# A change to a kernel

A Trainium2 kernel in Tile. Each change is traced through the code before it is run; then its result is given, and at the end why.

## The kernel

This version passes the check below. Parts that the changes do not touch are left out, as marked.

~~~python
import math
from contextlib import ExitStack, nullcontext
import concourse.bass as bass
import concourse.tile as tile
from concourse import mybir
from concourse.bass import IndirectOffsetOnAxis
from concourse.masks import make_identity
from concourse._compat import with_exitstack
F32 = mybir.dt.float32
I32 = mybir.dt.int32
AF = mybir.ActivationFunctionType
OP = mybir.AluOpType
AX = mybir.AxisListType
PSUM = bass.MemoryType.PSUM
DRAM = bass.MemoryType.DRAM
P = 128
D = 256
TD = 32
GH = 4
DK = (D - TD) // GH
PROJ = D - 2 * TD
# ... lines 22 to 31 left out
KC = 4 * CAP
VC = KC + PROJ
QC = VC + PROJ
ROW = QC + DK
WC = ROW - KC
TAILH = PROJ - 3 * DK
# ... lines 38 to 40 left out
KEEP = PROJ + 2 * TD
# ... lines 42 to 46 left out
def bc(ap, axis, n):
    u = ap.unsqueeze(axis)
    shape = list(u.shape)
    shape[axis] = n
    return u.to_broadcast(shape)
def slots_of_blocks(N, E, NB):
    mean = E / N - 1.0
# ... lines 54 to 56 left out
    slots = []
    for i in range(NB):
        f = min(1.0 - (NB - 1 - i) * P / N, 1.0)
        f += 3.0 * math.sqrt(f * (1.0 - f) / N)
        k, c = 0, p[0]
        while k < CAP - 1 and c < f:
            k += 1
            c += p[k]
        slots.append(min(k + 1, CAP))
    slots[-1] = CAP
    return slots
@with_exitstack
def gnn_mix_moe_kernel(ctx: ExitStack, tc: tile.TileContext, a, out):
    nc = tc.nc
    N = a["x"].shape[0]
    E = a["src"].shape[0]
    T = a["L0_gnn_Wk"].shape[0]
# ... lines 74 to 80 stand in the diff
    rows = [P] * FULL + ([TAIL] if TAIL else [])
    NTR = len(rows)
    FC = F // P
    INV_SQRT_DK = 1.0 / math.sqrt(DK)
    slots = slots_of_blocks(N, E, NT)
    JS = (N - T) // P + T
    dram = ctx.enter_context(tc.tile_pool(name="dram", bufs=1, space=DRAM))
    table = dram.tile([NP + (2 + JS) * P, ROW], F32, name="table")
    xkeep = dram.tile([NP, D], F32, name="xkeep")
    JT = (2 * N - NE) // P + NE
    DZ = D + 2
    zbuf = dram.tile([(JT + 2) * P, DZ], F32, name="zbuf")
# ... lines 93 to 98 stand in the diff
    gbuf = dram.tile([T, 2 * DZ], F32, name="gbuf")
    recs = dram.tile([P * EW + LIST, 4], F32, name="recs")
    ends = dram.tile([P * LR, ET], F32, name="ends")
    order = dram.tile([NP, 4], F32, name="order")
    kept = [dram.tile([P, EDGE * c], F32, name=f"kept{i}") for i, c in enumerate(slots)]
    merged = [dram.tile([NP + P, SROW], F32, name=f"merged{d}") for d in range(2)]
    const = ctx.enter_context(tc.tile_pool(name="const", bufs=1))
    ident = const.tile([P, P], F32, name="ident")
    make_identity(nc, ident)
    ones = const.tile([P, P], F32, name="ones")
    nc.vector.memset(ones, 1.0)
    one_c = ones[:, 0:1]
    eps_c = const.tile([P, 1], F32, name="eps_c")
    nc.vector.memset(eps_c, EPS)
    before = const.tile([P, P], F32, name="before")
    nc.gpsimd.affine_select(before, ones, pattern=[[-1, P]], compare_op=OP.is_gt, fill=0.0, base=0,
# ... lines 115 to 126 left out
    live = const.tile([P, 1], F32, name="live")
    nc.vector.tensor_scalar(live, pcol, float(TAIL), None, op0=OP.is_lt)
# ... lines 129 to 133 left out
    owner_s = const.tile([1, JS], I32, name="owner_s")
    sel_s = const.tile([T, JS], F32, name="sel_s")
    bad = const.tile([P, 5], F32, name="bad")
    nc.vector.memset(bad, 0.0)
    zero = const.tile([P, WC], F32, name="zero")
    nc.vector.memset(zero, 0.0)
    ordt = const.tile([P, NT, 4], F32, name="ordt")
    stats = ctx.enter_context(tc.tile_pool(name="stats", bufs=1))
    type_p = stats.tile([P, NT], I32, name="type_p")
    if NP > N:
# ... lines 144 to 147 left out
    if TAIL:
        nc.gpsimd.dma_start(type_p[:TAIL, FULL:], nt_in[FULL * P:].unsqueeze(1))
    first = ctx.enter_context(ExitStack())
    right = first.enter_context(ExitStack())
    ep = right.enter_context(tc.tile_pool(name="eprep", bufs=1, side="right"))
    e2 = right.enter_context(tc.tile_pool(name="eprep2", bufs=2, side="right"))
    ps_c = right.enter_context(tc.tile_pool(name="ps_c", bufs=1, space=PSUM, side="right"))
    def load_rows(eng, dst, src, size, width, c0, c1):
        full = max(size - c1, -1) // width + 1
        for p0, p1 in ((0, full // 16 * 16), (full // 16 * 16, full)):
            if p1 > p0:
                eng.dma_start(dst[p0:p1, :], bass.AP(tensor=src.tensor, offset=src.offset + p0 * width + c0,
                                                     ap=[[width, p1 - p0], [1, c1 - c0]]))
        n = size - full * width - c0
        if n > 0:
            eng.dma_start(dst[full:full + 1, :n], bass.AP(tensor=src.tensor, offset=src.offset + full * width + c0,
                                                          ap=[[width, 1], [1, n]]))
    idx = ep.tile([P, EW + 1], I32, name="idx")
    nc.vector.memset(idx, N)
    load_rows(nc.sync, idx, a["dst"], E, EW, 0, EW + 1)
    turned = first.enter_context(tc.tile_pool(name="turned", bufs=1))
    normed = ExitStack()
    XN = normed.enter_context(tc.tile_pool(name="normed", bufs=1, side="right")).tile([P, NT, DX], F32, name="XN")
    XNT = turned.tile([P, 2, NP], F32, name="XNT")
    GROUP = 6
    groups = [(t, min(GROUP, FULL - t)) for t in range(0, FULL, GROUP)] + ([(FULL, 1)] if NP > N else [])
    if NP > N:
        nc.vector.memset(XN[:, FULL, :], 0.0)
    home_i = stats.tile([P, NT], I32, name="home_i")
    nc.gpsimd.iota(home_i, pattern=[[P, NT]], base=0, channel_multiplier=1)
    nc.vector.tensor_copy(XN[:, :, D], home_i)
    for i, (t, n) in enumerate(groups):
        eng = nc.sync if i % 2 == 0 else nc.scalar
        if t < FULL:
            eng.dma_start(XN[:, t:t + n, :D], a["x"][t * P:(t + n) * P, :].rearrange("(t p) d -> p t d", p=P))
        elif TAIL:
            eng.dma_start(XN[:TAIL, FULL, :D], a["x"][FULL * P:, :])
    mw = first.enter_context(tc.tile_pool(name="mixw", bufs=1))
    wqkv = mw.tile([P, 2, 3, D], F32, name="wqkv")
    for i, k in enumerate(("wq", "wk", "wv")):
# ... lines 188 to 197 stand in the diff
    nc.vector.tensor_scalar(bq1, bqc, 1.0, None, op0=OP.add)
    heads = mw.tile([P, P // MD], F32, name="heads")
    nc.gpsimd.affine_select(heads, ones[:, :P // MD], pattern=[[-MD, P // MD]], compare_op=OP.is_ge,
                            fill=0.0, base=0, channel_multiplier=1)
    nc.gpsimd.affine_select(heads, heads, pattern=[[MD, P // MD]], compare_op=OP.is_ge,
                            fill=0.0, base=MD - 1, channel_multiplier=-1)
    state = mw.tile([P, 2, P + P // MD], F32, name="state")
    zp = first.enter_context(tc.tile_pool(name="zero", bufs=1))
    none = ep.tile([P, ROW], F32, name="none")
    nc.gpsimd.memset(none, -1.0)
# ... lines 208 to 213 stand in the diff
    nc.gpsimd.dma_start(recs[P * EW:, :], zero[:LIST, :4])
    wp = first.enter_context(tc.tile_pool(name="wproj", bufs=1))
    w = wp.tile([P, T, 2, WC], F32, name="w")
    def transposed(dst, src, pool, name):
        p = pool.tile([P, 2, P], F32, name=name)
        for c in range(2):
            nc.tensor.transpose(p[:, c, :], src[:, c * P:(c + 1) * P], ident)
        nc.scalar.copy(dst, p)
    def running(gp, src, n, shape, name):
        dst, step = gp.tile(shape, F32, name=name), 1
        while step <= n:
            nc.vector.tensor_copy(dst[:, :step], src[:, :step])
            nc.vector.tensor_tensor(dst[:, step:], src[:, step:], src[:, :n + 1 - step], OP.add)
            src, dst, step = dst, src, 2 * step
        return src
    def sorted_rows(gp, ps_r, pick, K, J):
        S3 = [P, NT, K]
# ... lines 231 to 234 left out
        nc.tensor.matmul(total.rearrange("p t e -> p (t e)"), ones, pv, start=True, stop=True)
        run = gp.tile([P, NT + 1, K], F32, name="run0")
        nc.vector.memset(run[:, 0, :], 0.0)
        nc.vector.tensor_copy(run[:, 1:, :], total)
        run = running(gp, run, NT, [P, NT + 1, K], "run1")
        sa = gp.tile([P, K + 1], F32, name="tiles0")
# ... lines 241 to 245 left out
        sa = running(gp, sa, K, [P, K + 1], "tiles1")
# ... lines 247 to 250 left out
        done = gp.tile([P, J, K], F32, name="done")
        nc.vector.tensor_tensor(done, bc(sa[:, 1:], 1, J), bc(iota, 2, K), OP.is_le)
        own = gp.tile([P, J], F32, name="own")
        nc.vector.tensor_reduce(own, done, AX.X, OP.add)
        nc.vector.tensor_scalar(own, own, float(K - 1), None, op0=OP.min)
        base = gp.tile(S3, F32, name="base")
        nc.vector.tensor_tensor(base, run[:, :NT, :], rank, OP.add)
        start = gp.tile([P, K], F32, name="start")
        nc.vector.tensor_scalar(start, sa[:, :K], float(P), None, op0=OP.mult)
        nc.vector.tensor_tensor(base, base, bc(start, 1, NT), OP.add)
        return base, own
    def row_of(gp, hots, base, K, far, dst):
        at = gp.tile([P, NT, K], F32, name="at")
        nc.vector.tensor_tensor(at, hots, base, OP.mult)
        ra = gp.tile([P, NT], F32, name="ra")
        nc.vector.tensor_reduce(ra, at, AX.X, OP.add)
        if NP > N:
# ... lines 268 to 272 left out
    def scatter_rows(buf, idx, src, group):
        i = nc.gpsimd.indirect_dma_start(out=buf[:, :], out_offset=IndirectOffsetOnAxis(ap=idx, axis=0),
                                         in_=src, in_offset=None)
# ... lines 276 to 281 left out
    def owner_of(eng, stage, owner, j, most):
        with tc.issue_after(last[eng, stage, j - 2]) if j > 1 else nullcontext():
            return getattr(nc, eng).value_load(owner[0:1, j:j + 1], min_val=0, max_val=most - 1)
# ... lines 285 to 291 left out
    nc.vector.tensor_reduce(bad[:, 0:1], down, AX.X, OP.max)
    ps = ps_c.tile([P, LR, P], F32, name="ps_first")
    for r in range(LR):
        nc.tensor.transpose(ps[:, r, :], nf[:, r * ET:r * ET + 1].to_broadcast([P, P]), ident)
    firsts = ep.tile([P, LR * P], F32, name="firsts")
    nc.scalar.copy(firsts, ps.rearrange("p r q -> p (r q)"))
    node_i = ep.tile([P, NT], I32, name="node_i")
    nc.gpsimd.iota(node_i, pattern=[[P, NT]], base=0, channel_multiplier=1)
    rec = ep.tile([P, NT, 4], F32, name="rec")
    node = rec[:, :, 0]
# ... lines 302 to 308 stand in the diff
    row_i = ep.tile([P, NT], I32, name="row_i")
# ... lines 310 to 319 stand in the diff
        nc.vector.tensor_copy(type_f, type_p)
        nc.vector.tensor_scalar(gtype, type_f, 0.0, None, op0=OP.max)
        pick = gp.tile([P, NT, T], F32, name="pick")
        nc.vector.tensor_tensor(pick, bc(type_f, 2, T), bc(seq[:, :T], 1, NT), OP.is_equal)
        base, own = sorted_rows(gp, ps_r, pick, T, JS)
        row_of(gp, pick, base, T, JS * P, stype_f)
        nc.vector.tensor_copy(stype, stype_f)
        nc.vector.tensor_copy(owner_s, own[0:1, :])
        nc.vector.tensor_scalar(sel_s, own[:T, :], pcol[:T], None, op0=OP.is_equal)
    mv = stats.tile([P, NT, 2], F32, name="mv_x")
    rs = stats.tile([P, NT], F32, name="r_x")
    with tc.tile_pool(name="ps_t", bufs=2, space=PSUM) as ps_t:
        for g0, gn in groups:
# ... lines 333 to 337 left out
            nc.scalar.activation(rs[:, gs], mv[:, gs, 1], AF.Sqrt, bias=eps_c)
            nc.vector.reciprocal(rs[:, gs], rs[:, gs])
            for t in range(g0, g0 + gn):
                nc.vector.tensor_scalar(XN[:, t, :D], XN[:, t, :D], mv[:, t, 0:1], rs[:, t:t + 1],
                                        op0=OP.subtract, op1=OP.mult)
                transposed(XNT[:, :, t * P:(t + 1) * P], XN[:, t, :D], ps_t, "pt")
# ... lines 344 to 347 left out
    nc.vector.scalar_tensor_tensor(start[:, :NT], row, float(ET), within, op0=OP.mult, op1=OP.add)
# ... lines 349 to 353 left out
    ps = ps_c.tile([P, NT], F32, name="ps_next")
    nc.tensor.matmul(ps, shift[:, 0, :], start[:, :NT], start=True, stop=False)
    nc.tensor.matmul(ps, shift[:, 1, :], start[:, 1:], start=False, stop=True)
    deg = ep.tile([P, NT], F32, name="deg")
    nc.vector.tensor_tensor(deg, ps, start[:, :NT], OP.subtract)
    if NP > N:
        nc.vector.tensor_scalar(deg[:, FULL:], deg[:, FULL:], live, None, op0=OP.mult)
    over = ep.tile([P, 2, NT], F32, name="over")
    nc.vector.tensor_scalar(over[:, 0, :], deg, float(CAP), None, op0=OP.is_gt)
    nc.vector.tensor_scalar(over[:, 1, :], deg, 0.0, None, op0=OP.is_lt)
    nc.vector.tensor_reduce(bad[:, 1:2], over.rearrange("p k t -> p (k t)"), AX.X, OP.max)
# ... lines 365 to 370 stand in the diff
        kind = gp.tile([P, NT], F32, name="kind")
        nc.vector.tensor_copy(kind, rec[:, :, 2])
        pick = gp.tile([P, NT, K], F32, name="pick")
        nc.vector.tensor_tensor(pick, bc(kind, 2, K), bc(seq[:, :K], 1, NT), OP.is_equal)
        run = gp.tile([P, NT + 1, K], F32, name="run0")
        nc.vector.memset(run[:, 0, :], 0.0)
        nc.vector.tensor_copy(run[:, 1:, :], pick)
        run = running(gp, run, NT, [P, NT + 1, K], "run")
        ps = ps_d.tile([P, K], F32, name="ps_tot")
        nc.tensor.matmul(ps, ones, run[:, NT, :], start=True, stop=True)
        tot = gp.tile([P, K + 1], F32, name="tot0")
        nc.vector.memset(tot[:, 0:1], 0.0)
        nc.vector.tensor_copy(tot[:, 1:], ps)
        tot = running(gp, tot, K, [P, K + 1], "tot")
        place = gp.tile([P, NT], F32, name="place")
        step = 512 // K
        for t0 in range(0, NT, step):
            n = min(step, NT - t0)
            pr = ps_d.tile([P, step, K], F32, name="pr", bufs=1)
# ... lines 390 to 396 stand in the diff
        place_i = ep.tile([P, NT], I32, name="place_i")
        nc.vector.tensor_copy(place_i, place)
    normed.close()
    wb = ep.tile([P, 2, TD], F32, name="wb")
    for i, k in enumerate(("w_time", "b_time")):
        s = a[f"L0_gnn_{k}"]
        nc.scalar.dma_start(wb[:, i, :], bass.AP(tensor=s.tensor, offset=s.offset, ap=[[0, P], [1, TD]]))
    most = ep.tile([P, 4], F32, name="most")
    QT = EW // 4
    for q in range(4):
# ... lines 407 to 414 stand in the diff
        rc = e2.tile([P, QT, 4], F32, name="rc")
        nc.vector.tensor_copy(rc[:, :, 0], ri)
        for k, c in ((1, 1), (2, 0), (3, 2)):
            nc.scalar.activation(rc[:, :, k], raw[:, :, c], AF.Ln, bias=one_c)
        nc.vector.tensor_reduce(most[:, q:q + 1], rc[:, :, 1:], AX.XY, OP.max, apply_absolute_value=True)
        nc.scalar.dma_start(recs[:P * EW, :].rearrange("(p t) c -> p t c", t=EW)[:, q * QT:(q + 1) * QT, :], rc)
    def load_w(dst, src, eng):
        for c in range(2):
            eng.dma_start(dst[:, :, c, :], src[:, c * P:(c + 1) * P, :].rearrange("t p o -> p t o"))
    def fold(dst, src):
        nc.vector.tensor_tensor(dst, src[..., :DK], src[..., DK:2 * DK], OP.add)
# ... lines 426 to 455 stand in the diff
    nc.vector.tensor_scalar(top[:, 0:1], top[:, 0:1], top[:, 1:2], top[:, 2:3], op0=OP.mult, op1=OP.add)
    nc.vector.tensor_scalar(bad[:, 4:5], top[:, 0:1], 2.0 * HALF_TURN, None, op0=OP.is_gt)
# ... lines 458 to 463 stand in the diff
    ps_kv = mix_ps.enter_context(tc.tile_pool(name="ps_kv", bufs=2, space=PSUM))
    acc = [ps_s.tile([P, 512], F32, name=f"acc{c}") for c in range(2)]
    VB = 3
    vs = [ms.tile([P, 2, P + 1], F32, name=f"v{i}", bufs=1) for i in range(VB)]
    for v in vs:
# ... lines 469 to 484 stand in the diff
    for c in range(2):
        nc.vector.tensor_tensor(
            state[:, c, :P].rearrange("p (h e) -> p h e", e=MD),
            acc[c][:, :P].rearrange("p (h e) -> p h e", e=MD), bc(heads, 2, MD), OP.mult)
        nc.vector.tensor_scalar(state[:, c, P:], heads, acc[c][:, P:P + 1], None, op0=OP.mult)
    mix_ps.close()
    right.close()
    wb2 = first.enter_context(tc.tile_pool(name="bias", bufs=1))
    mx = first.enter_context(tc.tile_pool(name="mix", bufs=2))
    ord_i = const.tile([P, 3, NT], I32, name="ord_i")
    counts = const.tile([P, NT, 2], F32, name="counts")
    minus = const.tile([P, NT], F32, name="minus")
    def ordered():
        for k, c in enumerate((0, 1, 3)):
            nc.vector.tensor_copy(ord_i[:, k, :], ordt[:, :, c])
        full = wb2.tile([P, NT], F32, name="full")
        nc.vector.tensor_scalar(minus, ordt[:, :, 0], -1.0, None, op0=OP.mult)
        nc.vector.tensor_scalar(counts[:, :, 1], ordt[:, :, 2], 2.0, None, op0=OP.mult)
        for i, c in enumerate(slots):
            nc.vector.tensor_scalar(counts[:, i, 0:1], counts[:, i, 1:], -2.0 * c, None, op0=OP.add)
        nc.vector.tensor_scalar(full, counts[:, :, 0], 0.0, None, op0=OP.is_gt)
        nc.vector.tensor_reduce(bad[:, 2:3], full, AX.X, OP.max)
    consts = const.tile([P, 2], F32, name="consts")
# ... lines 508 to 514 stand in the diff
        G = work[i, "G"] = bp.tile([P, 4 * CAP], F32, name="G", bufs=4)
        gather_rows(G[:, :4 * c], recs, ord_i[:, 1, i:i + 1])
    def compare_list(i):
        c, h = slots[i], slots[i] // 2
        deg = ordt[:, i, 2:3]
        g = work[i, "G"][:, :4 * c].rearrange("p (s c) -> p s c", c=4)
        KT = work[i, "KT"] = bp.tile([P, EDGE * CAP], F32, name="KT", bufs=3)
        k = KT[:, :3 * c].rearrange("p (m s) -> p s m", m=3)
        V = work[i, "V"] = bp.tile([P, CAP], F32, name="V")
        nc.vector.tensor_scalar(V[:, :c], seq[:, :c], deg, None, op0=OP.is_lt)
        nc.vector.scalar_tensor_tensor(k[:, :, 0], g[:, :, 0], spare, V[:, :c], op0=OP.subtract, op1=OP.mult)
        nc.scalar.activation(k[:, :, 0], k[:, :, 0], AF.Identity, bias=spare)
        nc.scalar.activation(k[:, :, 2], V[:, :c], AF.Identity, bias=consts[:, 1:], scale=-NEG)
# ... lines 528 to 541 left out
    def finish_list(i):
        c, h = slots[i], slots[i] // 2
        G, KT, V, (q1, q2) = (work.pop((i, n)) for n in ("G", "KT", "V", "q"))
# ... lines 545 to 554 left out
        nc.scalar.activation(k[:, :, 1], twin[:, :c], AF.Identity, bias=minus[:, i:i + 1], scale=-TWIN)
# ... lines 556 to 558 left out
        nc.scalar.activation(R[:, :c], key[:, :c], AF.Identity, bias=consts[:, 0:1])
        for m in range(3):
            nc.scalar.copy(R[:, (m + 1) * CAP:(m + 1) * CAP + c], own[:, :, 2 - m, 0])
        nc.sync.dma_start(kept[i], KT[:, :EDGE * c])
        work[i, "R"] = R
    def write_list(i):
        at = bp.tile([P, 1], I32, name="at")
        nc.gpsimd.tensor_copy(at, ord_i[:, 0, i:i + 1])
        scatter_rows(table, at, work.pop((i, "R")), "table")
    n_lists = [0]
    def lists():
        u = n_lists[0]
        n_lists[0] += 1
        blocks = list(reversed(range(NT)))
        if u + 2 < NT:
            fetch_list(blocks[u + 2])
        if 0 < u <= NT:
            finish_list(blocks[u - 1])
        if u < NT:
# ... lines 578 to 587 stand in the diff
        ps_q = ps_pool.enter_context(tc.tile_pool(name="ps_q", bufs=1, space=PSUM))
        def turn_tile(j):
            xTs[j] = mp.tile([P, 2, P], F32, name="xT", bufs=4)
            transposed(xTs[j], xrs[j][:, :D], ps_p, "ps_xt")
        def project(j):
# ... lines 593 to 608 stand in the diff
            nc.gpsimd.tensor_copy(to, tnode[:, j:j + 1])
            i = nc.gpsimd.indirect_dma_start(out=table[:, :], out_offset=IndirectOffsetOnAxis(ap=to, axis=0), in_=prow,
                                             in_offset=None, element_offset=KC)
            tc.declare_no_dep(i.ins, group="table", reason="each row and part has its own place")
# ... lines 613 to 627 stand in the diff
            cols = slice(t0 * P, (t0 + nt) * P)
            qT = mx.tile([P, 2, 4 * P], F32, name="qT", bufs=2)
            for c in range(2):
                ps = ps_q.tile([P, 512], F32, name="ps_q")
                for i in range(2):
                    nc.tensor.matmul(ps[:, :nt * P], wqkv[:, i, 0, c * P:(c + 1) * P], XNT[:, i, cols],
                                     start=(i == 0), stop=(i == 1))
                low = mx.tile([P, 4 * P], F32, name="lowq", bufs=1)
                nc.vector.tensor_scalar(low[:, :nt * P], ps[:, :nt * P], bqc[:, c:c + 1], 0.0, op0=OP.add, op1=OP.min)
                nc.scalar.activation(low[:, :nt * P], low[:, :nt * P], AF.Exp)
                nc.vector.scalar_tensor_tensor(qT[:, c, :nt * P], ps[:, :nt * P], bq1[:, c:c + 1], low[:, :nt * P],
# ... lines 639 to 641 left out
        def mixes(t):
# ... lines 643 to 649 left out
            qT = qTs.pop(t)
# ... lines 651 to 658 left out
        def turns(t):
            oTs[t] = mx.tile([P, 2, P], F32, name="oT")
            transposed(oTs[t], os.pop(t), ps_p, "ps_xt")
        def puts(t):
            ps = ps_q.tile([P, D], F32, name="ps_y")
            oT = oTs.pop(t)
# ... lines 665 to 668 left out
        def mix(t):
            if t > 2:
                nc.sync.dma_start(xkeep[(t - 3) * P:(t - 2) * P, :], xts.pop(t - 3))
# ... lines 672 to 685 left out
        for j in range(JS):
# ... lines 687 to 690 left out
            prow = project(j)
# ... lines 692 to 701 left out
            place(j, prow)
        for u in range(JS // 2, T + 2):
# ... lines 704 to 708 left out
        ps_pool.close()
    first.close()
    nodes = table[:NP + P, :]
    def fill_rows():
        nc.sync.dma_start(abuf.rearrange("(t p) d -> p t d", p=P), bc(zero[:, :D], 1, JS + 1))
        nc.sync.dma_start(zbuf.rearrange("(t p) d -> p t d", p=P), bc(zero[:, :DZ], 1, JT + 2))
    edge_blocks(tc, a, nodes, kept, abuf, slots, ordt, ord_i, counts, bad, ident, ones, scatter_rows, gather_rows,
                fill_rows, INV_SQRT_DK)
    late = ctx.enter_context(tc.tile_pool(name="late", bufs=1))
    X = late.tile([P, NT, D], F32, name="X")
    Z = late.tile([P, NT, 2, DZ], F32, name="Z")
# ... lines 720 to 723 left out
    wout = ctx.enter_context(ExitStack())
    wp = wout.enter_context(tc.tile_pool(name="wout", bufs=1, side="right"))
    wa = wp.tile([P, T, 2 * D], F32, name="wa")
    step = 4
    for k in range(0, T, step):
        n = min(step, T - k)
        nc.sync.dma_start(wa[:, k:k + n, :], wsum[:, k:k + n, :])
    ba = wp.tile([T, D], F32, name="ba")
    nc.scalar.dma_start(ba, a["L0_gnn_ba"])
    with tc.tile_pool(name="flag", bufs=1) as fp, tc.tile_pool(name="ps_f", bufs=1, space=PSUM) as ps_f:
        any_bad = fp.tile([P, 1], F32, name="any_bad")
        nc.vector.tensor_reduce(any_bad, bad, AX.X, OP.max)
        ps = ps_f.tile([P, 1], F32, name="ps_bad")
        nc.tensor.matmul(ps, ones, any_bad, start=True, stop=True)
        general = fp.tile([1, 1], I32, name="general")
        nc.vector.tensor_scalar(general, ps[0:1, :], 0.5, None, op0=OP.is_gt)
        take = nc.values_load(general[0:1, 0:1], min_val=0, max_val=1)
# ... lines 741 to 743 left out
    op = wout.enter_context(tc.tile_pool(name="out", bufs=4, side="right"))
    def deviation(mv, rs, gs):
        nc.scalar.activation(rs[:, gs], mv[:, gs, 1], AF.Sqrt, bias=eps_c)
    def scales_of(mv, rs, ms, gs):
        nc.vector.reciprocal(rs[:, gs], rs[:, gs])
        nc.vector.scalar_tensor_tensor(ms[:, gs], mv[:, gs, 0], -1.0, rs[:, gs], op0=OP.mult, op1=OP.mult)
    def spans(n, step):
        return [(k, min(k + step, n)) for k in range(0, n, step)]
# ... lines 752 to 754 left out
    def moments(mv, t, src, name):
        st = stats.tile([P, nc.vector.BN_STATS_DIM], F32, name=f"s_{name}", bufs=4)
        nc.vector.bn_stats(st, src)
        nc.vector.bn_aggr(mv[:, t, :], st)
    QUAD = 4
    with tc.tile_pool(name="ps_out", bufs=QUAD, space=PSUM) as ps_out, tc.manual_schedule():
        mv, rs, ms = statistics(JS, "y")
        ars, yrs, agTs = {}, {}, {}
        def load(j):
            ars[j] = op.tile([P, D], F32, name="ar", bufs=2 * QUAD)
            nc.sync.dma_start(ars[j], abuf[j * P:(j + 1) * P, :])
            yrs[j] = op.tile([P, DX], F32, name="yr", bufs=4 * QUAD)
            nc.sync.dma_start(yrs[j], xbuf[j * P:(j + 1) * P, :])
        def turn(j):
            agTs[j] = op.tile([P, 2, P], F32, name="agT", bufs=2 * QUAD)
            transposed(agTs[j], ars.pop(j), ps_out, "ps_at")
        def scale_rows(t):
            gather_rows(Z[:, t].rearrange("p k d -> p (k d)"), gbuf, gtype[:, t:t + 1])
        def shift_rows(t):
            nc.vector.tensor_tensor(X[:, t, :], X[:, t, :], Z[:, t, 1, :D], OP.add)
        def write(j0, j1):
            for j in range(j0, j1):
                yo = op.tile([P, D], F32, name="yo")
                nc.scalar.activation(yo, yrs.pop(j)[:, :D], AF.Identity, bias=ms[:, j:j + 1], scale=rs[:, j:j + 1])
# ... lines 779 to 787 left out
        for i, (j0, j1) in enumerate(groups):
# ... lines 789 to 798 left out
            for j in range(j0, j1):
                kp = nc.tensor.value_load(owner_s[0:1, j:j + 1], min_val=0, max_val=T - 1)
                ps = ps_out.tile([P, D], F32, name="ps_yo")
                nc.tensor.matmul(ps, sel_s[:, j:j + 1].to_broadcast([T, P]), ba, start=True, stop=False)
                agT = agTs.pop(j)
                for c in range(2):
                    nc.tensor.matmul(ps, agT[:, c, :],
                                     wa[:, bass.ds(kp, 1), c * D:(c + 1) * D].rearrange("p t o -> p (t o)"),
# ... lines 807 to 815 left out
            scales_of(mv, rs, ms, slice(j0, j1))
# ... lines 817 to 823 left out
    wout.close()
    with tc.tile_pool(name="moec", bufs=1) as mc, tc.tile_pool(name="moew", bufs=1) as mw:
        w2 = mw.tile([P, NE, FC, D], F32, name="w2")
# ... lines 827 to 832 left out
        with tc.tile_pool(name="gate", bufs=1) as gp, tc.tile_pool(name="gate2", bufs=2) as g2, tc.tile_pool(
            name="ps_g", bufs=2, space=PSUM
        ) as ps_g, tc.tile_pool(name="ps_r", bufs=1, space=PSUM) as ps_r:
# ... lines 836 to 838 left out
            src = a["L0_ffn_gate_b"]
            nc.sync.dma_start(gbias, bass.AP(tensor=src.tensor, offset=src.offset, ap=[[0, P], [1, NE]]))
# ... lines 841 to 844 left out
            mv, rs, ms = statistics(NT, "z")
# ... lines 846 to 848 left out
            with tc.manual_schedule():
# ... lines 850 to 860 left out
                def gates(t0, t1):
                    def norm(t, k):
                        nc.scalar.activation(Z[:, t, k, :D], X[:, t, :], AF.Identity, bias=ms[:, t:t + 1],
# ... lines 864 to 877 left out
                for i, (t0, t1) in enumerate(parts):
# ... lines 879 to 882 left out
                    for t in range(t0, t1):
# ... lines 884 to 887 left out
                        if t == t0 and i > 0:
                            scales_of(mv, rs, ms, slice(*parts[i - 1]))
# ... lines 890 to 892 left out
                scales_of(mv, rs, ms, slice(*parts[-1]))
# ... lines 894 to 897 left out
            for c in range(FC):
                ps = ps_g.tile([P, NE], F32, name="ps_b1")
                nc.tensor.transpose(ps, b1r[:, c * P:(c + 1) * P], ident[:NE, :NE])
                nc.scalar.copy(b1[:, c, :], ps)
            S3 = [P, NT, NE]
            tops, hots = [], []
            for i in range(2):
                top = gp.tile([P, NT], F32, name=f"top{i}")
                nc.vector.tensor_reduce(top, L, AX.X, OP.max)
                at = gp.tile(S3, F32, name="at")
                nc.vector.tensor_tensor(at, L, bc(top, 2, NE), OP.is_equal)
                nc.vector.tensor_tensor(at, at, bc(late, 1, NT), OP.mult)
                first = gp.tile([P, NT], F32, name="first")
                nc.vector.tensor_reduce(first, at, AX.X, OP.min)
                h = gp.tile(S3, F32, name=f"h{i}")
                nc.vector.tensor_tensor(h, bc(late, 1, NT), bc(first, 2, NE), OP.is_equal)
# ... lines 914 to 924 left out
            if NP > N:
# ... lines 926 to 942 left out
            for t in range(NT):
# ... lines 944 to 946 left out
                nc.scalar.copy(gT, ps)
# ... lines 948 to 951 left out
        for i, k in enumerate(("gamma", "beta")):
            src = a[f"L0_ffn_{k}"]
            nc.scalar.dma_start(gam[:, i, :], bass.AP(tensor=src.tensor, offset=src.offset, ap=[[0, P], [1, D]]))
        with tc.tile_pool(name="moe", bufs=3) as mo, tc.tile_pool(name="ps_x", bufs=2, space=PSUM) as ps_x, tc.tile_pool(
            name="ps_h", bufs=3, space=PSUM
        ) as ps_h, tc.tile_pool(name="ps_e", bufs=3, space=PSUM) as ps_e:
            for j in range(JT):
                ep, ea, es = (owner_of(eng, "moe", owner, j, NE) for eng in ("tensor", "scalar", "sync"))
                w1 = mo.tile([P, 2, F], F32, name="w1")
                last["sync", "moe", j] = nc.sync.dma_start(w1, a["L0_ffn_w1"][bass.ds(es, 1)].rearrange("e (c p) f -> p (e c) f", p=P)).ins
                zr = mo.tile([P, DZ], F32, name="zr", bufs=4)
# ... lines 963 to 974 left out
                for f in range(FC):
                    for c in range(2):
                        nc.tensor.matmul(ps[:, f, :], w1[:, c, f * P:(f + 1) * P], zT[:, c, :], start=(c == 0), stop=(c == 1))
                    last["scalar", "moe", j] = nc.scalar.activation(hT[:, f, :], ps[:, f, :], AF.Relu,
                                                             bias=b1[:, f, bass.ds(ea, 1)]).ins
                py = ps_e.tile([P, D], F32, name="ps_e")
                for f in range(FC):
                    last["tensor", "moe", j] = nc.tensor.matmul(
                        py, hT[:, f, :], w2[:, bass.ds(ep, 1), f, :].rearrange("p e o -> p (e o)"),
# ... lines 984 to 991 left out
        with tc.tile_pool(name="fin", bufs=4) as fo, tc.tile_pool(name="ps_fin", bufs=6, space=PSUM) as ps_fin:
            mv, rs, ms = statistics(NT, "f")
            LN = 3
            parts = spans(NTR, LN)
            with tc.manual_schedule():
# ... lines 997 to 1016 left out
                def close(t0, t1):
                    for t in range(t0, t1):
                        n = rows[t]
                        y = fo.tile([P, D], F32, name="yn")
                        nc.scalar.activation(y, Z[:, t, 0, :D], AF.Identity, bias=ms[:, t:t + 1], scale=rs[:, t:t + 1])
                        nc.vector.tensor_tensor(y, y, gam[:, 0, :], OP.mult)
                        nc.vector.tensor_tensor(y, y, X[:, t, :], OP.add)
                        nc.sync.dma_start(out[t * P:t * P + n, :], y[:n, :])
# ... lines 1025 to 1027 left out
                for i, (t0, t1) in enumerate(parts):
# ... lines 1029 to 1032 left out
                    for t in range(t0, t1):
                        z = Z[:, t, 0, :D]
                        nc.vector.tensor_tensor(z, z, sums.pop(t), OP.add)
                        moments(mv, t, z, "f")
                        if t == t0 and i > 0:
                            scales_of(mv, rs, ms, slice(*parts[i - 1]))
                    if i > 0:
                        close(*parts[i - 1])
                    deviation(mv, rs, slice(t0, t1))
                scales_of(mv, rs, ms, slice(*parts[-1]))
                close(*parts[-1])
def edge_blocks(tc, a, table, kept, abuf, slots, ordt, ord_i, counts, bad, ident, ones, scatter_rows, gather_rows,
                between, scale):
    nc = tc.nc
    one_c = ones[:, 0:1]
    pieces, chunks = {}, []
    line = list(reversed(range(len(slots))))
# ... lines 1050 to 1055 left out
    with ExitStack() as ctx:
        one = ctx.enter_context(tc.tile_pool(name="e1", bufs=1))
        two = ctx.enter_context(tc.tile_pool(name="e2", bufs=2))
        keepp = ctx.enter_context(tc.tile_pool(name="ekeep", bufs=9))
        rowp = ctx.enter_context(tc.tile_pool(name="erow", bufs=AHEAD + 1))
        psa = ctx.enter_context(tc.tile_pool(name="ps_a", bufs=1, space=PSUM))
        psu = ctx.enter_context(tc.tile_pool(name="ps_u", bufs=5, space=PSUM))
        pt = psa.tile([P, P], F32, name="pt")
        nc.tensor.matmul(pt[:, 0:1], ones, bad[:, 4:5], start=True, stop=True)
        fair = one.tile([P, 1], F32, name="fair")
        nc.vector.tensor_scalar(fair, pt[:, 0:1], 0.5, 0.5, op0=OP.is_lt, op1=OP.mult)
        w3 = one.tile([P, TD], F32, name="w3")
        b3 = one.tile([P, TD], F32, name="b3")
        for dst, k in ((w3, "w_time"), (b3, "b_time")):
            s = a[f"L0_gnn_{k}"]
            nc.scalar.dma_start(dst, bass.AP(tensor=s.tensor, offset=s.offset, ap=[[0, P], [1, TD]]))
# ... lines 1072 to 1098 left out
        def origins(i):
# ... lines 1100 to 1104 left out
            nc.scalar.copy(tail[:, :TAILH], query[:, :TAILH])
            nc.scalar.activation(tail[:, TAILH:].rearrange("p (d j) -> p d j", d=2), bc(query[:, TAILH:], 1, 2),
                                 AF.Identity, bias=one_c)
# ... lines 1108 to 1113 left out
        def compare(q):
            i, s0, s1 = chunks[q]
            key = chk[q]["row"][:, :s1 - s0, :CAP]
            for s in range(s1 - s0):
                nc.scalar.activation(key[:, s, :], key[:, s, :], AF.Square, bias=chk[q]["b"]["k"][:, s0 + s, 1:2])
            nc.scalar.activation(key, key, AF.Relu, bias=one_c, scale=-1.0, accum_out=found[:, q:q + 1])
        def find(q):
# ... lines 1121 to 1128 left out
            kh = bass.AP(tensor=rowt.tensor, offset=rowt.offset + KC,
# ... lines 1130 to 1132 left out
        def angles(q, between):
# ... lines 1134 to 1138 left out
            nc.scalar.copy(lT[:6 * n, :], pt[:6 * n, :])
            keep = keepp.tile([P, CHUNK, KEEP], F32, name="keep")
            te = two.tile([P, 2, CHUNK, 2 * TD], F32, name="te")
            nc.scalar.copy(keep[:, :n, :PROJ], rowt[:, :n, VC:QC])
            between()
            for k, to in ((2, te[:, 1, :n, :]), (0, keep[:, :n, PROJ:]), (1, te[:, 0, :n, :])):
# ... lines 1145 to 1160 left out
        def logits(q):
# ... lines 1162 to 1171 left out
            nc.vector.scalar_tensor_tensor(rowt[:, :n, 6 * TD:8 * TD], keep[:, :n, PROJ:], -0.5, qf,
# ... lines 1173 to 1204 left out
        def weigh(q):
# ... lines 1206 to 1211 left out
            v1 = keep[:, :n, 3 * DK:PROJ]
            nc.vector.tensor_tensor(v1, v1, bc(b["both"][:, s0:s1, 3], 2, TAILH), OP.mult)
            vt = keep[:, :n, PROJ:].rearrange("p s (m j) -> p s m j", j=TD)
# ... lines 1215 to 1217 left out
        def sums(i):
# ... lines 1219 to 1223 left out
            nc.vector.tensor_scalar(ag[:, PROJ + TD:], es, -2.0, counts[:, i, 1:], op0=OP.mult, op1=OP.add)
        def take(i):
            nc.scalar.copy(blk[i]["ag"][:, :PROJ + TD], blk[i]["pa"][:, :PROJ + TD])
        def finish(i):
            b = blk.pop(i)
            ag, pa = b["ag"], b["pa"]
            at = ag[:, PROJ:PROJ + TD]
            nc.vector.tensor_tensor(at, at, pa[:, PROJ + TD:], OP.add)
            nc.vector.tensor_scalar(at, at, -2.0, b["sm"][:, 6:7], op0=OP.mult, op1=OP.add)
# ... lines 1233 to 1239 left out
        for q, (i, s0, s1) in enumerate(chunks):
            ends[q] = i if s1 == slots[i] else None
        with tc.manual_schedule():
# ... lines 1243 to 1250 left out
            for q in range(n):
# ... lines 1252 to 1263 left out
                if over is not None:
                    softmax_two(over)
                    j0 = q - len(pieces[over])
                    for j in range(j0, q):
                        weigh(j)
# ... lines 1269 to 1274 left out
                at = line.index(i) + 3
                if s0 == 0 and at < len(line):
                    load(line[at])
                    blk[line[at]]["late"] = q + 4
# ... lines 1279 to 1289 left out
            for j in range(n - len(pieces[line[-1]]), n):
                weigh(j)
# ... lines 1292 to 1297 left out
def edge_tiles(tc, a, table, recs, ends, acc, abuf, stype, ident, before, spare, one_c, scatter_rows, NT, EP,
# ... lines 1299 to 1301 left out
    NP = NT * P
    with ExitStack() as ctx:
        one = ctx.enter_context(tc.tile_pool(name="g1", bufs=1))
        wk = ctx.enter_context(tc.tile_pool(name="g2", bufs=2))
        psl = ctx.enter_context(tc.tile_pool(name="ps_l", bufs=1, space=PSUM))
# ... lines 1307 to 1313 left out
        for dst, k in ((w3, "w_time"), (b3, "b_time")):
            s = a[f"L0_gnn_{k}"]
            nc.scalar.dma_start(dst, bass.AP(tensor=s.tensor, offset=s.offset, ap=[[0, P], [1, TD]]))
# ... lines 1317 to 1319 left out
        with tc.For_i(0, EP, P) as e:
            rec = wk.tile([P, 5], F32, name="rec")
            nc.sync.dma_start(rec[:, :4], recs[bass.ds(e, P), :])
            nc.sync.dma_start(rec[:, 4:], flat[bass.ds(e, P), :])
# ... lines 1324 to 1334 left out
            for k, c in enumerate((2, 1, 3)):
# ... lines 1336 to 1341 left out
            for m in range(2):
                nc.vector.tensor_copy(kv[:, :, m, :PROJ], ab[:, :, KC + m * PROJ:KC + (m + 1) * PROJ])
                nc.vector.tensor_copy(kv[:, :, m, PROJ:], te[:, 1:, :])
# ... lines 1345 to 1348 left out
            same = wk.tile([P, 2, P], F32, name="same")
            cnt = wk.tile([P, 2], F32, name="cnt")
            junk = wk.tile([P, P], F32, name="junk")
            wr = wk.tile([P, 2], I32, name="wr")
            for d in range(2):
                nc.tensor.transpose(pn[:, d, :], nf[:, d:d + 1].to_broadcast([P, P]), ident)
            for d in range(2):
                nc.vector.tensor_scalar(neg[:, d, :], pn[:, d, :], nf[:, d:d + 1], NEG, op0=OP.not_equal, op1=OP.mult)
                nc.vector.scalar_tensor_tensor(junk, pn[:, d, :], nf[:, d:d + 1], before, op0=OP.is_equal,
                                               op1=OP.mult, accum_out=cnt[:, d:d + 1])
            nc.scalar.activation(same, neg, AF.Relu, bias=one_c)
# ... lines 1360 to 1370 left out
            for d in range(2):
                pl = psl.tile([P, GH, P], F32, name="pl")
                for h in range(GH):
                    nc.tensor.transpose(pl[:, h, :], att[:, d, h:h + 1].to_broadcast([P, P]), ident)
                for h in range(GH):
                    nc.vector.tensor_tensor_reduce(junk, pl[:, h, :], neg[:, d, :], 1.0, 3.0 * NEG, OP.add, OP.max,
# ... lines 1377 to 1384 left out
            for k, old in enumerate((att, g[:, :, :GH])):
# ... lines 1386 to 1392 left out
            nc.scalar.copy(vv[:, :, :, DK], ex[:, 0])
            nc.scalar.copy(val[:, :, GH * HV:], bc(te[:, 0, :], 1, 2))
# ... lines 1395 to 1418 left out
_INS = [
    "x", "src", "dst", "edge_attr_5", "node_type_19",
    "L0_gnn_Wk", "L0_gnn_bk", "L0_gnn_Wq", "L0_gnn_bq", "L0_gnn_Wv", "L0_gnn_bv", "L0_gnn_Wa", "L0_gnn_ba",
    "L0_gnn_gamma", "L0_gnn_beta", "L0_gnn_w_time", "L0_gnn_b_time",
    "L0_mix_wq", "L0_mix_bq", "L0_mix_wk", "L0_mix_bk", "L0_mix_wv", "L0_mix_bv", "L0_mix_wo", "L0_mix_bo",
# ... lines 1424 to 1444 left out
~~~

## The check

Each version is built for the chip and then run in the instruction-level simulator with its race detector on. The run must end, and the outputs must be finite and agree with the reference within bounds. A version can fail by a data race, a semaphore race, a deadlock, NaN or inf, wrong values, a read of memory that it has not written, or a refusal by the build. The simulator fills memory that was never written with NaN and refuses most reads of bytes that still belong to an earlier tile. Tile gives a tile its slot at its first write; tiles of one tag take their slots in the order in which the code first writes them, while other ready work may be reordered; a deadlock over slots is found when the kernel is built.

## Change 1, to the kernel above

~~~diff
--- before.py
+++ after.py
@@ -74,7 +74,7 @@
     NE, _, F = a["L0_ffn_w1"].shape
     NT = N // P + 1
     NP = NT * P
-    LR = 2
+    LR = 4
     ET = -(-E // (P * LR * 2)) * 2
     EW = LR * ET
     FULL, TAIL = N // P, N % P
@@ -93,6 +93,7 @@
     ybuf = dram.tile([2 * NP + JT * P, D], F32, name="ybuf")
     DX = D + 1
     xbuf = dram.tile([(JS + 1) * P, DX], F32, name="xbuf")
+    bbuf = dram.tile([T, WC], F32, name="bbuf")
     abuf = dram.tile([(JS + 1) * P, D], F32, name="abuf")
     obuf = dram.tile([NP + (1 + JS) * P, D], F32, name="obuf")
     wsum = dram.tile([P, T, 2 * D], F32, name="wsum")
@@ -188,10 +189,10 @@
         nc.sync.dma_start(wqkv[:, :, i, :], a[f"L0_mix_{k}"].rearrange("(c p) o -> p c o", p=P))
     wo = mw.tile([P, 2, D], F32, name="wo")
     nc.sync.dma_start(wo, a["L0_mix_wo"].rearrange("(c p) o -> p c o", p=P))
-    bkv = mw.tile([1, 2, D], F32, name="bkv")
+    bkv = mw.tile([P, 2, D], F32, name="bkv")
     for i, k in enumerate(("bk", "bv")):
-        nc.scalar.dma_start(bkv[:, i, :], a[f"L0_mix_{k}"].unsqueeze(0))
-    nc.vector.tensor_scalar(bkv[:, 0, :], bkv[:, 0, :], 1.0, None, op0=OP.add)
+        src = a[f"L0_mix_{k}"]
+        nc.scalar.dma_start(bkv[:, i, :], bass.AP(tensor=src.tensor, offset=src.offset, ap=[[0, P], [1, D]]))
     bqc = mw.tile([P, 2], F32, name="bqc")
     nc.scalar.dma_start(bqc, a["L0_mix_bq"].rearrange("(c p) -> p c", p=P), allow_slow_non_contiguous=True)
     bq1 = mw.tile([P, 2], F32, name="bq1")
@@ -208,6 +209,14 @@
     blank = zp.tile([P, DX], F32, name="blank")
     nc.vector.memset(blank[:, :D], 0.0)
     nc.vector.tensor_scalar(blank[:, D:], spare, float(P), None, op0=OP.add)
+    scales = zp.tile([T, 2, DZ], F32, name="scales")
+    nc.vector.memset(scales, 0.0)
+    for i, k in enumerate(("gamma", "beta")):
+        nc.gpsimd.dma_start(scales[:, i, :D], a[f"L0_gnn_{k}"])
+    bo = zp.tile([T, D], F32, name="bo")
+    src = a["L0_mix_bo"]
+    nc.gpsimd.dma_start(bo, bass.AP(tensor=src.tensor, offset=src.offset, ap=[[0, T], [1, D]]))
+    nc.vector.tensor_tensor(scales[:, 1, :D], scales[:, 1, :D], bo, OP.add)
     nc.gpsimd.dma_start(table[NP:NP + P, :], none)
     if NP > N:
         nc.gpsimd.dma_start(table[N:NP, :], none[:NP - N, :])
@@ -302,7 +311,7 @@
     nc.vector.tensor_copy(node, node_i)
     row = ep.tile([P, NT], F32, name="row")
     for t in range(NT):
-        junk = e2.tile([P, ET], F32, name="junk")
+        junk = e2.tile([P, max(ET, LR * P)], F32, name="junk", bufs=1)
         nc.vector.tensor_scalar(junk[:, :LR * P], firsts, node[:, t:t + 1], 0.0, op0=OP.is_lt, op1=OP.add,
                                 accum_out=row[:, t:t + 1])
     nc.vector.tensor_scalar(row, row, -1.0, 0.0, op0=OP.add, op1=OP.max)
@@ -310,10 +319,10 @@
     nc.vector.tensor_copy(row_i, row)
     within = ep.tile([P, NT], F32, name="within")
     for t in range(NT):
-        er = e2.tile([P, ET], F32, name="er", bufs=4)
+        er = e2.tile([P, ET], F32, name="er", bufs=6)
         counted = gather_rows(er, ends, row_i[:, t:t + 1]).ins
-        junk = e2.tile([P, ET], F32, name="junk")
-        nc.vector.tensor_scalar(junk, er, node[:, t:t + 1], 0.0, op0=OP.is_lt, op1=OP.add,
+        junk = e2.tile([P, max(ET, LR * P)], F32, name="junk", bufs=1)
+        nc.vector.tensor_scalar(junk[:, :ET], er, node[:, t:t + 1], 0.0, op0=OP.is_lt, op1=OP.add,
                                 accum_out=within[:, t:t + 1])
     with tc.tile_pool(name="sort", bufs=1) as gp, tc.tile_pool(name="ps_r", bufs=1, space=PSUM) as ps_r:
         type_f = gp.tile([P, NT], F32, name="type_f")
@@ -365,6 +374,8 @@
     nc.vector.tensor_scalar(rec[:, :, 2], deg, 0.0, float(CAP), op0=OP.max, op1=OP.min)
     nc.vector.tensor_copy(rec[:, :, 3], stype_f)
     K = LIST
+    weigh = ExitStack()
+    wqp = weigh.enter_context(tc.tile_pool(name="wq", bufs=2))
     with tc.tile_pool(name="dsort", bufs=1, side="right") as gp, tc.tile_pool(
         name="ps_d", bufs=1, space=PSUM, side="right"
     ) as ps_d:
@@ -390,7 +401,7 @@
             flat = pr[:, :n, :].rearrange("p t k -> p (t k)")
             nc.tensor.matmul(flat, before, pick[:, t0:t0 + n, :].rearrange("p t k -> p (t k)"), start=True, stop=False)
             nc.tensor.matmul(flat, ones, run[:, t0:t0 + n, :].rearrange("p t k -> p (t k)"), start=False, stop=True)
-            at = gp.tile([P, step, K], F32, name="at", bufs=2)
+            at = gp.tile([P, step, K], F32, name="at")
             nc.vector.tensor_tensor(at[:, :n, :], pr[:, :n, :], bc(tot[:, :K], 1, n), OP.add)
             nc.vector.tensor_tensor(at[:, :n, :], at[:, :n, :], pick[:, t0:t0 + n, :], OP.mult)
             nc.vector.tensor_reduce(place[:, t0:t0 + n], at[:, :n, :], AX.X, OP.add)
@@ -407,8 +418,8 @@
         ri = e2.tile([P, QT], I32, name="ri")
         raw = e2.tile([P, QT, 5], F32, name="raw")
         if (q + 1) * QT > E % EW:
-            nc.gpsimd.memset(ri, N)
-            nc.gpsimd.memset(raw, 0.0)
+            nc.vector.memset(ri, N)
+            nc.vector.memset(raw, 0.0)
         load_rows(nc.scalar, ri, a["src"], E, EW, q * QT, (q + 1) * QT)
         load_rows(nc.scalar, raw.rearrange("p t c -> p (t c)"), a["edge_attr_5"], 5 * E, 5 * EW, 5 * q * QT,
                   5 * (q + 1) * QT)
@@ -426,30 +437,22 @@
         nc.vector.tensor_tensor(dst, dst, src[..., 2 * DK:3 * DK], OP.add)
         nc.vector.tensor_tensor(dst[..., :TAILH], dst[..., :TAILH], src[..., 3 * DK:], OP.add)
     b = wp.tile([T, WC], F32, name="b")
-    with tc.tile_pool(name="wq", bufs=2) as wqp:
-        nc.sync.dma_start(b[:, :PROJ], a["L0_gnn_bk"])
-        nc.sync.dma_start(b[:, PROJ:2 * PROJ], a["L0_gnn_bv"])
-        bq = wqp.tile([T, PROJ], F32, name="bq", bufs=1)
-        nc.sync.dma_start(bq, a["L0_gnn_bq"])
-        fold(b[:, 2 * PROJ:], bq)
-        load_w(w[:, :, :, :PROJ], a["L0_gnn_Wk"], nc.sync)
-        load_w(w[:, :, :, PROJ:2 * PROJ], a["L0_gnn_Wv"], nc.sync)
-        step = 4
-        for k in range(0, T, step):
-            n = min(step, T - k)
-            wq = wqp.tile([P, step, 2, PROJ], F32, name="wq")
-            load_w(wq[:, :n], a["L0_gnn_Wq"][k:k + n], nc.sync)
-            fold(w[:, k:k + n, :, 2 * PROJ:].rearrange("p t c o -> p (t c) o"),
-                 wq[:, :n].rearrange("p t c o -> p (t c) o"))
-    scales = zp.tile([T, 2, DZ], F32, name="scales")
-    nc.vector.memset(scales, 0.0)
-    for i, k in enumerate(("gamma", "beta")):
-        nc.sync.dma_start(scales[:, i, :D], a[f"L0_gnn_{k}"])
-    bo = zp.tile([T, D], F32, name="bo")
-    src = a["L0_mix_bo"]
-    nc.sync.dma_start(bo, bass.AP(tensor=src.tensor, offset=src.offset, ap=[[0, T], [1, D]]))
-    nc.vector.tensor_tensor(scales[:, 1, :D], scales[:, 1, :D], bo, OP.add)
-    nc.sync.dma_start(gbuf, scales.rearrange("t i d -> t (i d)"))
+    nc.sync.dma_start(b[:, :PROJ], a["L0_gnn_bk"])
+    nc.sync.dma_start(b[:, PROJ:2 * PROJ], a["L0_gnn_bv"])
+    bq = wqp.tile([T, PROJ], F32, name="bq", bufs=1)
+    nc.sync.dma_start(bq, a["L0_gnn_bq"])
+    fold(b[:, 2 * PROJ:], bq)
+    load_w(w[:, :, :, :PROJ], a["L0_gnn_Wk"], nc.sync)
+    load_w(w[:, :, :, PROJ:2 * PROJ], a["L0_gnn_Wv"], nc.sync)
+    step = 1
+    for k in range(0, T, step):
+        n = min(step, T - k)
+        wq = wqp.tile([P, step, 2, PROJ], F32, name="wq")
+        load_w(wq[:, :n], a["L0_gnn_Wq"][k:k + n], nc.sync)
+        fold(w[:, k:k + n, :, 2 * PROJ:].rearrange("p t c o -> p (t c) o"),
+             wq[:, :n].rearrange("p t c o -> p (t c) o"))
+    nc.sync.dma_start(bbuf, b)
+    weigh.close()
     top = ep.tile([P, 3], F32, name="top")
     nc.vector.tensor_reduce(top[:, 0:1], most, AX.X, OP.max)
     nc.vector.tensor_reduce(top[:, 1:], wb, AX.X, OP.max, apply_absolute_value=True)
@@ -458,6 +461,8 @@
     for t in range(NT):
         scatter_rows(order, place_i[:, t:t + 1], rec[:, t, :], "order")
     nc.gpsimd.dma_start(ordt, order.rearrange("(t p) c -> p t c", p=P))
+    nc.gpsimd.dma_start(gbuf, scales.rearrange("t i d -> t (i d)"))
+    mp = first.enter_context(tc.tile_pool(name="mproj", bufs=2))
     mix_ps = ExitStack()
     ms = right.enter_context(tc.tile_pool(name="mixs", bufs=2, side="right"))
     ps_s = mix_ps.enter_context(tc.tile_pool(name="ps_s", bufs=1, space=PSUM))
@@ -469,16 +474,17 @@
         nc.vector.memset(v[:, :, P:], 1.0)
     for t, n in enumerate(rows):
         ps = ps_kv.tile([P, 512], F32, name="ps_kv")
-        nc.tensor.matmul(ps, ones[0:1, :], bkv.rearrange("p i d -> p (i d)"), start=True, stop=False)
         for c in range(2):
-            nc.tensor.matmul(ps, XNT[:, c, t * P:(t + 1) * P], wqkv[:, c, 1:3, :], start=False, stop=(c == 1))
+            nc.tensor.matmul(ps, XNT[:, c, t * P:(t + 1) * P], wqkv[:, c, 1:3, :], start=(c == 0), stop=(c == 1))
+        k = ms.tile([P, D], F32, name="k")
+        nc.vector.tensor_tensor(k, ps[:, :D], bkv[:, 0, :], OP.add)
         low = ms.tile([P, D], F32, name="low")
-        nc.vector.tensor_scalar(low, ps[:, :D], -1.0, 0.0, op0=OP.add, op1=OP.min)
+        nc.vector.tensor_scalar(low, k, 0.0, None, op0=OP.min)
         nc.scalar.activation(low, low, AF.Exp)
-        k = ms.tile([P, D], F32, name="k")
-        nc.vector.tensor_tensor(k, ps[:, :D], low, OP.max)
         v = vs[t % VB]
-        nc.scalar.copy(v[:, :, :P], ps[:, D:].rearrange("p (c e) -> p c e", c=2))
+        nc.vector.tensor_tensor(v[:, :, :P], ps[:, D:].rearrange("p (c e) -> p c e", c=2),
+                                bkv[:, 1, :].rearrange("p (c e) -> p c e", c=2), OP.add)
+        nc.vector.scalar_tensor_tensor(k, k, 1.0, low, op0=OP.add, op1=OP.max)
         for c in range(2):
             nc.tensor.matmul(acc[c][:, :P + 1], k[:n, c * P:(c + 1) * P], v[:n, c, :],
                              start=(t == 0), stop=(t == NTR - 1))
@@ -508,7 +514,6 @@
     nc.vector.memset(consts[:, 0:1], -1.0)
     nc.vector.memset(consts[:, 1:], NEG)
     bp = first.enter_context(tc.tile_pool(name="bprep", bufs=2, side="right"))
-    mp = first.enter_context(tc.tile_pool(name="mproj", bufs=2, side="right"))
     work = {}
     def fetch_list(i):
         c = slots[i]
@@ -578,10 +583,13 @@
             compare_list(blocks[u])
         if 1 < u <= NT + 1:
             write_list(blocks[u - 2])
-    xrs, xTs = {}, {}
+    xrs, xTs, biases = {}, {}, {}
     def load_tile(j):
-        xrs[j] = mp.tile([P, DX], F32, name="xr", bufs=4)
+        xrs[j] = mp.tile([P, DX], F32, name="xr", bufs=5)
         nc.sync.dma_start(xrs[j], xbuf[j * P:(j + 1) * P, :])
+        biases[j] = mp.tile([P, WC], F32, name="bias", bufs=5)
+        ks = nc.sync.value_load(owner_s[0:1, j:j + 1], min_val=0, max_val=T - 1)
+        nc.sync.dma_start(biases[j], bbuf[bass.ds(ks, 1), :].to_broadcast([P, WC]))
     with tc.manual_schedule():
         ps_pool = ExitStack()
         ps_p = ps_pool.enter_context(tc.tile_pool(name="ps_p", bufs=2, space=PSUM))
@@ -593,16 +601,15 @@
             kp = nc.tensor.value_load(owner_s[0:1, j:j + 1], min_val=0, max_val=T - 1)
             ps = ps_p.tile([P, 512], F32, name="ps")
             xT = xTs.pop(j)
-            nc.tensor.matmul(ps[:, :WC], sel_s[:, j:j + 1].to_broadcast([T, P]), b, start=True, stop=False)
             for c in range(2):
                 nc.tensor.matmul(ps[:, :WC], xT[:, c, :], w[:, bass.ds(kp, 1), c, :].rearrange("p t o -> p (t o)"),
-                                 start=False, stop=(c == 1))
+                                 start=(c == 0), stop=(c == 1))
             far = mp.tile([P, 1], F32, name="far")
             xr = xrs.pop(j)
             nc.vector.tensor_scalar(far, xr[:, D:], float(NP + P), float(j * P), op0=OP.is_ge, op1=OP.mult)
             nc.vector.tensor_tensor(tnode[:, j:j + 1], far, xr[:, D:], OP.add)
-            prow = mp.tile([P, WC], F32, name="prow", bufs=4)
-            nc.scalar.copy(prow, ps[:, :WC])
+            prow = mp.tile([P, WC], F32, name="prow", bufs=3)
+            nc.vector.tensor_tensor(prow, ps[:, :WC], biases.pop(j), OP.add)
             return prow
         def place(j, prow):
             to = mp.tile([P, 1], I32, name="to", bufs=3)
@@ -613,15 +620,15 @@
             tc.add_to_no_dep_group("table", i.ins)
         halves = {}
         def sum_weights(u):
+            if 1 < u <= T + 1:
+                nc.sync.dma_start(wsum[:, u - 2, :], halves.pop(u - 2)[:, 0])
             if u < T:
-                h = halves[u] = mp.tile([P, 2, 2 * D], F32, name="h", bufs=3)
+                h = halves[u] = mp.tile([P, 2, 2 * D], F32, name="h", bufs=2)
                 nc.sync.dma_start(h.rearrange("p i (c o) -> p i c o", c=2),
                                   a["L0_gnn_Wa"][u].rearrange("(i c p) o -> p i c o", i=2, p=P))
             if 0 < u <= T:
                 h = halves[u - 1]
                 nc.vector.tensor_tensor(h[:, 0], h[:, 0], h[:, 1], OP.add)
-            if 1 < u <= T + 1:
-                nc.sync.dma_start(wsum[:, u - 2, :], halves.pop(u - 2)[:, 0])
         qTs, oTs, os, xts = {}, {}, {}, {}
         def queries(t0):
             nt = min(4, NT - t0)
~~~

### Trace

1. Diff in order, no judgement.
   - `LR` 2→4, which feeds `ET`, `EW`, `ends`, `recs`, `ps_first`, `firsts`.
   - New DRAM tile `bbuf` [T, WC].
   - `bkv` becomes [P, 2, D], loaded by a step-0 broadcast; its +1 goes.
   - `scales` and `bo` are built earlier, with loads on the GpSimd queue.
   - `junk` is widened with bufs=1; `er` bufs 4→6.
   - `wqp` opens before `dsort`; `at` has one buffer.
   - `ri`/`raw` memsets move to VectorE.
   - Weight loads use `step = 1`, then `b` goes to `bbuf` and `weigh.close()` runs.
   - The `gbuf` store moves to GpSimd; `mproj` opens on the left side, earlier.
   - The mix loop adds biases on VectorE.
   - `load_tile` also fetches `biases[j]`; `project` drops the bias matmul and adds on VectorE.
   - `prow` bufs 4→3; `h` bufs 3→2, with its store moved first.

2. `LR = 4`. `ps_first` is `[P, LR, P]` F32: 4·128·4 = 2048 bytes, exactly one 2 KiB bank, the unit of one TensorE output group. Each transpose writes 512 bytes at r = 0..3, filling bytes 0 to 2047. `firsts` is [P, 512], and `ps.rearrange("p r q -> p (r q)")` gives 512 as well. `row` counts entries below the node, so the (r, q) order does not affect it.
   `EW = LR * ET` is a multiple of 4, so `QT = EW // 4` = ET is exact and four trips of q cover every column. `start = row*ET + within` still addresses a flat position, because row p·4+r of `ends` begins at flat position (p·4+r)·ET. Lines 285–291, which fill `nf`, are left out, but the printed use `nf[:, r * ET:r * ET + 1]` is general in LR.

3. `junk`. Could a 512-wide write overrun? Both sites now allocate `max(ET, LR * P)`; the first writes `junk[:, :LR * P]`, the second `junk[:, :ET]` against `er` of width ET. With one buffer, consecutive ops share a slot, so Tile makes each write wait until the tile before it has had its last use, which is its own write, as nobody reads `junk`. `er` with six slots only lets more gathers run ahead. The later read of `row` is a tile dependency. Closed.

4. Early `scales`. Memset of [T, 2, DZ], then gamma and beta into columns :D, then `bo` through a T-row broadcast, then the in-place add on rows 0..T-1. Each is a tracked access of a tile, so the memset precedes the gamma and beta loads, and the add follows the beta and `bo` loads. The later `nc.gpsimd.dma_start(gbuf, scales...)` reads bytes that the memset covered in full, including the two spare columns. `zp` belongs to `first`, closed long after. `gbuf` is read by `scale_rows` after that, as a tracked DRAM tile.

5. Pool order. Left side of `first`: `turned`, `mixw`, `zero`, `wproj`, then `wq` through `weigh`. `sort` closed before `wq` opens; `dsort` is on the right, above `XN`, and leaves before `normed.close()`. No left pool opens between `wq` opening and `weigh.close()`, so `wq` is on top when closed. Then `mproj` opens, followed by `bias` and `mix`. `bprep` alone goes right, after `right.close()`. Nesting holds.

6. Space. WC = 2·192+56 = 440, so a `bias` slot is 1760 bytes and five are 8800. `mproj` is near 31.5 KB: `xr` 5140, `bias` 8800, `xT` 4096, `prow` 5280, `h` 8192. It now lives during the mix loop, where `XN` (NT·1028 bytes) has already gone through `normed.close()`. In the `dsort` phase `wq` adds 2·1536+768 = 3840 bytes while `at` and `junk` lose a buffer each. N and E are not printed, so no total can be formed; nothing printed shows an overflow.

7. Weights with `step = 1`. k = 0: `wq[:, :1]` is filled by two DMAs from `a["L0_gnn_Wq"][0:1]`; `fold` writes `w[:, 0:1, :, 384:440]`. The middle trips alternate two slots; k = T-1 gives n = 1. `fold` reads 56+56+56+24 = 192 columns. `b` receives columns 0:192, 192:384 and 384:440, so all 440 are written before `dma_start(bbuf, b)` reads them. `step` is reassigned to 4 before `wa`, so that loop is untouched.

8. Mix arithmetic. Old: ps held x+1, and the result was max(x+1, exp(min(x, 0))). New: `k` = ps + bk, `low` = exp(min(k, 0)), then `scalar_tensor_tensor(k, k, 1.0, low, op0=OP.add, op1=OP.max)` gives max(k+1, low). For x = 2 both give 3; for x = -1 both give exp(-1). `v` = ps + bv, and its ones column is set outside the loop.
   Each VectorE op has one PSUM input and one SBUF input, within the Trainium skill's PSUM rule of at most one PSUM tensor input. The first matmul now has `start=(c == 0)`, so the group still opens by clearing the bank's `has_written` bits. On the last tile `k[:n]` and `v[:n]` use valid rows only.

9. `biases[j]`. Is `bbuf` written before it is read? It is one tracked DRAM tile, and Tile gives the load a wait on the store's completion; queue order alone would not do, as the Trainium skill's DMA page says two DMAs on one queue are not ordered. The row comes from `ks = nc.sync.value_load(owner_s[0:1, j:j + 1], min_val=0, max_val=T - 1)`, inside [T, WC]. `owner_s` is a VectorE copy of `own`, capped at K-1, the source from which `sel_s` was one-hot encoded, so the same row is chosen. `[1, WC]` spread to `[P, WC]` is a repeated source, which the DMA page allows. The register is used at once by the following DMA.

10. Slots in the manual schedule. Could `bias` starve? `load_tile(j)` writes it and `project(j)` pops it, as with `xr`. The depth of run-ahead sits in unchanged, left-out lines that previously worked with four `xr`; five of each exceed that. `prow` with three slots: `project(3)` needs `place(0, prow)`'s scatter finished, and that scatter was written in trip 0. The wait points backwards, so no cycle.

11. `h` with two slots. u = 0 loads h0; u = 1 loads h1 and adds h0; u = 2 stores h0 and then loads h2 into h0's slot; u = T stores T-2 and adds T-1; u = T+1 stores T-1. Had the store remained last, the u = 2 load would have waited on a later store on the same queue; with the store first, the wait is on an earlier DMA. Closed.

12. `project` in PSUM. Two matmuls, c = 0 opening and c = 1 closing, cover `ps[:, :440]`, 1760 bytes in one bank. VectorE then adds `biases.pop(j)` into `prow`, and the tile dependency holds PE off until it has read. VectorE memset of `ri` and `raw` is SBUF only, ahead of loads into the same tiles.

13. Weighing: no printed line gives a certain or possible fault. The riskiest new access is the register-indexed broadcast read of `bbuf`, closed by `nc.sync.dma_start(bbuf, b)` on a tracked tile and by the bound `max_val=T - 1`. Residual doubt lies in the unformed SBUF total. The forecast is a pass.

Verdict before the run: it passes the check (chance of passing: 80 in 100).

### Result

The version passed the check. It also gave the right result on a Trainium2 chip.

## Why change 1 passed

A near version deadlocked:

~~~text
DeadlockException: Deadlock detected!
Tile h_1961 (needed by I-1962, InstDMACopy from kernel.py::625) is waiting for a slot of tag 'h' (without tag= or offset=, a tile's tag is its name) of pool 'mproj' (bufs=2); all of that tag's slots are held by h_1702, h_1838.
If the tiles on a line above must be live at the same time, raise bufs= for their tag or give some of them another tag.
  line 1448, in kernel: with _tile.TileContext(nc) as tc:
~~~

From that version to this one:

~~~diff
--- before.py
+++ after.py
@@ -588,5 +588,5 @@
         xrs[j] = mp.tile([P, DX], F32, name="xr", bufs=5)
         nc.sync.dma_start(xrs[j], xbuf[j * P:(j + 1) * P, :])
-        biases[j] = mp.tile([P, WC], F32, name="bias", bufs=4)
+        biases[j] = mp.tile([P, WC], F32, name="bias", bufs=5)
         ks = nc.sync.value_load(owner_s[0:1, j:j + 1], min_val=0, max_val=T - 1)
         nc.sync.dma_start(biases[j], bbuf[bass.ds(ks, 1), :].to_broadcast([P, WC]))
@@ -621,4 +621,6 @@
         halves = {}
         def sum_weights(u):
+            if 1 < u <= T + 1:
+                nc.sync.dma_start(wsum[:, u - 2, :], halves.pop(u - 2)[:, 0])
             if u < T:
                 h = halves[u] = mp.tile([P, 2, 2 * D], F32, name="h", bufs=2)
@@ -628,6 +630,4 @@
                 h = halves[u - 1]
                 nc.vector.tensor_tensor(h[:, 0], h[:, 0], h[:, 1], OP.add)
-            if 1 < u <= T + 1:
-                nc.sync.dma_start(wsum[:, u - 2, :], halves.pop(u - 2)[:, 0])
         qTs, oTs, os, xts = {}, {}, {}, {}
         def queries(t0):
~~~

The weakest place was tag `h`, cut from three slots to two. In `sum_weights(2)` the tiles of u = 0 and u = 1 hold both slots. The third tile gets its slot at its first write, the load from `a["L0_gnn_Wa"][u]`. That needs the first tile released, and its last reader is the store of `halves.pop(u - 2)[:, 0]` to `wsum`.

Here the `if 1 < u <= T + 1:` store stands before the `if u < T:` load on the same sync queue, so the load waits only on an earlier DMA. The add on `halves[0]` was issued at u = 1, so the store can run.

The near version issued the load first, inside `tc.manual_schedule()`, where, to judge by the deadlock, the written order was kept. The load waited for a slot that only the store behind it would free. Its message says this: `h_1961` is waiting on tag `h` of `mproj` (bufs=2), held by `h_1702` and `h_1838`. The kernel before the change had the store last too, but bufs=3 gave u = 2 a free slot, and the store of u = 2 preceded the load of u = 3.

The deciding rule comes from the message and the code: where the written order is kept, the slot that a first write needs must not be one that only work behind that write on the same queue would free. `bias` 4→5 also differs; the message does not name it.

The trace in hindsight. The forecast was right. Step 11 decided it: it ran u = 0, 1, 2 by hand and named the load waiting "on a later store on the same queue", the near version's deadlock.

One sentence of step 8 is false as written: "Each VectorE op has one PSUM input and one SBUF input" fits only the two bias adds that read `ps`. The `tensor_scalar` that makes `low` and the `scalar_tensor_tensor` read SBUF alone. Its conclusion, at most one PSUM input per op, still holds.

Step 10 rested on left-out lines: the run-ahead of `load_tile` and the unchanged placing of the calls are not printed; the pass settles that five `bias` and three `prow` slots suffice. Whether four `bias` slots would do is not run apart from the `h` fault. Step 2 relied on the left-out filling of `nf`, and step 6 formed no SBUF total; the pass settles both for these inputs. Step 6's sizes recount: 1760·5 = 8800, and 5140 + 8800 + 4096 + 5280 + 8192 = 31508 bytes.

To carry over. When a change cuts a tag's `bufs` under `tc.manual_schedule()`, run the loop to the first reuse of a slot and check that the last reader of the old tile is issued before the new tile's first write, above all when both are DMAs of one queue.
